# A change to a kernel

A Trainium2 kernel in raw Bass. Each change is traced through the code before it is run; then its result is given, and at the end why.

## The inputs

From the reference program:

~~~python
kernel_name = 'mk_pixart_seq_d1_seqx_r8_99ff40'
~~~

The reference program's inputs, by name, type and shape:

~~~text
x: float32 [8, 256, 128]
cond_1024: float32 [8, 128]
ctx_768: float32 [8, 1601, 96]
L0_xcond_ln1_w: float32 [128]
L0_xcond_ln1_b: float32 [128]
L0_xcond_g1_w: float32 [128, 128]
L0_xcond_g1_b: float32 [128]
L0_xcond_b1_w: float32 [128, 128]
L0_xcond_b1_b: float32 [128]
L0_xcond_ln2_w: float32 [128]
L0_xcond_ln2_b: float32 [128]
L0_xcond_g2_w: float32 [128, 128]
L0_xcond_g2_b: float32 [128]
L0_xcond_b2_w: float32 [128, 128]
L0_xcond_b2_b: float32 [128]
L0_xcond_sa_wq: float32 [128, 1024]
L0_xcond_sa_wkv: float32 [128, 2048]
L0_xcond_sa_wo: float32 [1024, 128]
L0_xcond_sa_bo: float32 [128]
L0_xcond_ca_lnc_w: float32 [96]
L0_xcond_ca_lnc_b: float32 [96]
L0_xcond_ca_wq: float32 [128, 1024]
L0_xcond_ca_wkv: float32 [96, 2048]
L0_xcond_ca_wo: float32 [1024, 128]
L0_xcond_ca_bo: float32 [128]
L0_xcond_ff_w1: float32 [128, 512]
L0_xcond_ff_b1: float32 [512]
L0_xcond_ff_w2: float32 [512, 128]
L0_xcond_ff_b2: float32 [128]
~~~

## The kernel

This version passes the check below. Parts that the changes do not touch are left out, as marked.

~~~python
from contextlib import ExitStack
import concourse.bass as bass
import numpy as np
from concourse import mybir
F32 = mybir.dt.float32
F32R = mybir.dt.float32r
ALU = mybir.AluOpType
ACT = mybir.ActivationFunctionType
AX = mybir.AxisListType
D = 128
DH = 64
PAIR = 2 * DH
N = 256
W = 2 * N
EPS = 1e-5
SCALE = DH ** -0.5
UNROLL = 4
# ... lines 18 to 24 stand in the diff
        self.lead = max(by for order in orders for _, _, by in order)
        self.lag = -min(by for order in orders for _, _, by in order)
        self.xuses = [w for w in self.pe if w[0] in xuses]
    @staticmethod
    def word(text):
        what, by = text.split("+") if "+" in text else (text, "0")
        name = what.rstrip("0123456789")
        return name, int("0" + what[len(name):]), int(by)
class Cross(Stage):
    def __init__(self, name, rows, keys, tile, chunk, pe, dve, act, pool, sp):
        super().__init__(name, pe, dve, act, pool, sp, ("q", "v", "sum", "o"))
        self.rows, self.keys, self.tile = rows, keys, tile
        self.tiles = [(a, min(tile, keys - a)) for a in range(0, keys, tile)]
        self.units = [list(range(a, min(a + 2, len(self.tiles)))) for a in range(0, len(self.tiles), 2)]
        cuts = list(range(0, keys, chunk))
        self.chunks = [(a, b - a) for a, b in zip(cuts, cuts[1:] + [keys])]
        self.vgroups = [list(range(a, min(a + 4, len(self.tiles)))) for a in range(0, len(self.tiles), 4)]
        self.width = keys + keys % 2
    def unit_of(self, key):
        return (key - 1) // (2 * self.tile)
    def chunk_of(self, c):
        last = self.tiles[self.units[c][-1]]
        return max(k for k, (a, _) in enumerate(self.chunks) if a < sum(last))
def block_kernel(nc, xT_in, cT_in, ctx_in, cols_in, cols96_in, ada_in, packs, w1_in, w2_in,
                 rope_in, ident_in, outT):
    T = xT_in.shape[1]
    B = T // N
    M = rope_in.shape[1] // 2 - N
    DC = cols96_in.shape[0]
    CT = -(-M // D)
    CW = CT * DC
    TAIL = M - (CT - 1) * D
    CG = -(-CT // 4)
    PAIRS = packs["sa"][0].shape[0]
    STEPS = B * PAIRS
    FF = w1_in.shape[1] // D
    LNC = 512
    NLN = T // LNC
# ... lines 63 to 70 stand in the diff
    CROSS = Cross("ca", DC, M, 124, 512,
                  "a4 k1+1 p2+-1 v3+-1 a5 n0 s4+-1 q+1 p3+-1 a6 s5+-1 p4+-1 v0 k2+1 n1 p5+-1 s6+-1 a0+1 v1 n2 s0 "
                  "a1+1 p6+-1 k3+1 v2 n3 s1 a2+1 sum+-1 k0+2 n4 s2 a3+1 p0 p1 o+-1 s3",
                  "am4 kc0+1 kt1+1 am5 qt+1 ka0+1 am6 qc+1 kl0+1 nm n0 kc1+1 ka1+1 kt2+1 kc2+1 n1 am0+1 kl1+1 ka2+1 am1+1 "
                  "kl2+1 kt3+1 am2+1 kc3+1 rc+-1 dv+-1 ka3+1 am3+1 kl3+1 ad+-1 kt0+2",
                  "e1+-1 e2+-1 kh3 e3+-1 ve3+-1 e4+-1 kh0+1 e5+-1 mr ve0 n0 qh+1 e6+-1 kh1+1 ve1 n1 e0 kh2+1 ve2 "
                  "oe+-1 n2",
                  "c4+-1 qa+1 c5+-1 cf+-1 c6+-1 ql+1 c1 c2 c3",
                  "w+2 k0+1 k1+1 q+1 wo k2+1 k3+1")
    assert B == PAIRS == 2 * UNROLL and LNC == 2 * N and T == GROUP * LNC
    assert all(B * M - b * (M - CW) >= 0 and (M - CW) * b + (512 - 4 * DC) * 3 <= TOK for b in range(B))
    with ExitStack() as ctx:
        def sb(name, shape, dt=F32):
            return ctx.enter_context(nc.sbuf_tensor(name, shape, dt))
        def sem(name):
            return ctx.enter_context(nc.semaphore(name))
        xT = sb("xT", [D, T])
        ainT = sb("ainT", [D, T])
        ctxT_all = sb("ctxT_all", [D, CTX])
        cols = sb("cols", [D, cols_in.shape[1]])
        cols96 = sb("cols96", [DC, 2])
        condT = sb("condT", [D, B])
        mod = sb("mod", [D, 4, B])
# ... lines 94 to 102 left out
        o_w = [sb(f"o_w{i}", [PAIR, D]) for i in range(PAIRS)]
# ... lines 104 to 109 left out
        QH, QL = ([sb(f"{name}{i}", [PAIR, N], F32R) for i in range(UNROLL)] for name in ("QH", "QL"))
# ... lines 111 to 122 left out
        oTs = [sb(f"oTs{i}", [PAIR, N]) for i in range(PAIRS)]
        csq = [rope[:, i * CW:(i + 1) * CW].rearrange("p (t c) -> p t c", c=DC) for i in range(2)]
        ctree = sb("ctree", [D, 2 * CT, DC // 2])
        cmean, cstd = sb("cmean", [D, B * CT]), sb("cstd", [D, B * CT])
        S = [ctx.enter_context(nc.psum_tensor(f"S{i}", [D, 2, W], F32)) for i in range(2)]
        PB = [ctx.enter_context(nc.psum_tensor(f"PB{i}", [D, 512], F32)) for i in range(3)]
        OB = ctx.enter_context(nc.psum_tensor("OB", [D, 512], F32))
        SP, MP, KB, XB = S[0], S[1], PB[0:2], PB[2]
# ... lines 131 to 137 left out
        modt = vpart(1, 2)[:, 0:4 * B].rearrange("p (k b) -> p k b", b=B)
# ... lines 139 to 153 left out
        class LayerNorm:
            def __init__(self, name, i, chunks, mean, var, spread, xc, sq, groups=None):
                self.i, self.chunks = i, chunks
                self.groups = groups or [list(range(len(chunks)))]
                self.group = [g for g, ks in enumerate(self.groups) for _ in ks]
                self.mean_bank, self.var_bank, self.spread_bank = mean, var, spread
                self.xc, self.sq = xc, sq
                self.mean = sem(name + "_mean")
                self.centred = sem(name + "_centred")
                self.squared = sem(name + "_squared")
                self.var = sem(name + "_var")
                self.std = sem(name + "_std")
                self.inv = sem(name + "_inverse")
                self.cast = sem(name + "_broadcast")
                self.unit = sem(name + "_unit")
                self.done = sem(name + "_done")
# ... lines 170 to 174 left out
        class ContextNorm:
            def __init__(self):
                self.load = [sem(f"ctx_loaded{b}") for b in range(B)]
                self.tree = sem("ctx_tree")
                self.mean = sem("ctx_mean")
                self.centred = sem("ctx_centred")
                self.squared = sem("ctx_squared")
                self.std = sem("ctx_std")
                self.inv = sem("ctx_inverse")
                self.unit = sem("ctx_unit")
                self.turned = sem("ctx_transposed")
                self.done = sem("ctx_done")
        class SelfSteps:
            def __init__(self, a):
                n = a.name
                self.w = [sem(f"{n}_weights_loaded{i}") for i in range(UNROLL)]
                self.wo = sem(n + "_wo_loaded")
                self.qk = sem(n + "_projected")
                self.t = sem(n + "_turned")
                self.c = sem(n + "_cosines")
                self.swap = [sem(f"{n}_swapped{i}") for i in range(SLOTS)]
                self.r = sem(n + "_rotated")
                self.h = sem(n + "_high")
                self.l = sem(n + "_low")
                self.v = sem(n + "_v_projected")
                self.ve = sem(n + "_v_read")
                self.a = sem(n + "_max_scores")
                self.am = sem(n + "_max")
                self.mr = [sem(f"{n}_max_rows{i}") for i in range(2)]
                self.s = sem(n + "_scores")
                self.e = sem(n + "_exp")
                self.pv = sem(n + "_pv")
                self.oe = sem(n + "_o_read")
                self.f = sem(n + "_fold")
                self.sum = sem(n + "_sum")
                self.inv = sem(n + "_sum_inverse")
                self.ot = sem(n + "_o_scaled")
                self.y = sem(n + "_y")
                self.added = sem(n + "_added")
        class CrossSteps:
            def __init__(self, a):
                n = a.name
                self.w = [sem(f"{n}_weights_loaded{i}") for i in range(UNROLL)]
                self.wo = [sem(f"{n}_wo_loaded{i}") for i in range(UNROLL)]
                self.qp = sem(n + "_q_projected")
                self.qt = sem(n + "_q_turned")
                self.qc = sem(n + "_q_cosines")
                self.qswap = [sem(f"{n}_q_swapped{i}") for i in range(2)]
                self.qa = sem(n + "_q_rotated")
                self.qh = sem(n + "_q_high")
                self.ql = sem(n + "_q_low")
                self.kp = sem(n + "_k_projected")
                self.kt = sem(n + "_k_turned")
                self.kc = sem(n + "_k_cosines")
                self.kswap = [sem(f"{n}_k_swapped{i}") for i in range(SLOTS)]
                self.ka = sem(n + "_k_rotated")
                self.kh = sem(n + "_k_high")
                self.kl = sem(n + "_k_low")
                self.vp = sem(n + "_v_projected")
                self.ve = sem(n + "_v_read")
                self.mp = sem(n + "_max_scores")
                self.am = sem(n + "_max_reduced")
                self.nm = sem(n + "_max")
                self.mr = [sem(f"{n}_max_rows{i}") for i in range(2)]
                self.s = sem(n + "_scores")
                self.e = sem(n + "_exp")
                self.pv = sem(n + "_pv")
                self.acc = sem(n + "_acc")
                self.fold = sem(n + "_fold")
                self.oe = sem(n + "_o_read")
                self.sum = sem(n + "_sum")
                self.inv = sem(n + "_sum_inverse")
                self.ot = sem(n + "_o_scaled")
                self.y = sem(n + "_y")
                self.added = sem(n + "_added")
        all_chunks = list(range(NLN))
        p_halves = [PR[0][:, 0], PR[0][:, 1], PR[1][:, 0], PR[1][:, 1]]
        LN1 = LayerNorm("ln1", 0, all_chunks, [SP[:, 0], SP[:, 1], MP[:, 0], MP[:, 1]], XB, [SP[:, 0], SP[:, 1]], p_halves,
# ... lines 253 to 259 left out
        LNL = LayerNorm("ln3_last", 1, all_chunks[-1:], [OB], XB, [OB], [turned[3]], [swapped[2]])
# ... lines 261 to 263 left out
        def run_steps(a, body, last=True):
            for j in range(-a.lead, STEPS + (a.lag if last else 0)):
# ... lines 266 to 268 left out
        def batch(J):
            return J // PAIRS
        def wait(eng, semaphore, value):
            if value > 0:
                eng.wait_ge(semaphore, value)
        def half(h):
            return slice(h * DH, (h + 1) * DH)
        a_ = CROSS
        NU, NK, NV = len(a_.units), len(a_.chunks), len(a_.vgroups)
        NM = 2 * NK - 1
        def in_order(order, do, ahead=()):
            def body(j):
                for what, k, by in order:
                    if 0 <= j + by < STEPS and (what, k, j + by) not in ahead:
                        do[what](j + by, k)
            return body
        def k_free(eng, J, c):
            wait(eng, x.s, times(J, NU) - 2 * NU + a_.unit_of(sum(a_.chunks[c])) + 1)
        def k_free_of_self(eng, J, c):
            if J < 2 and c < 2:
                wait(eng, z.s, STEPS - UNROLL + 2 * c + J + 1)
# ... lines 290 to 313 left out
        def q_bank(J):
            return MP[:, 0, 0:N] if J == 0 else XB[:, 0:N]
# ... lines 316 to 319 left out
        def last_step(words):
            def run(J, k):
                if J == STEPS - 1:
# ... lines 323 to 335 left out
        def last_self(do):
            return {"z" + w: (lambda k, w=w: do[w](STEPS - 1, k)) for w in do}
# ... lines 338 to 340 left out
        RAMP_PE = {61: "k0", 62: "k1 q0", 63: "k2"}
# ... lines 342 to 363 left out
        BLOCKS = [("sum", 0), ("sum", 1), ("var", 0), ("var", 1), ("sum", 2), ("sum", 3), ("var", 2), ("var", 3)]
# ... lines 365 to 370 left out
        def _(sp):
            def load_x(c):
                sp.dma_start(xT[:, c * LNC:(c + 1) * LNC], xT_in[:, c * LNC:(c + 1) * LNC]).then_inc(s_x[c], 16)
            load_x(0)
            for dst, source in ((condT, cT_in), (ada, ada_in), (cols, cols_in), (ident, ident_in)):
                sp.dma_start(dst[:], source).then_inc(s_const, 16)
            def self_weights(J, _):
                r = J % UNROLL
                kv, wq, _ = packs["sa"]
                wait(sp, z.v, J - UNROLL + 1)
                sp.dma_start(kv_w[r][:, :], kv[J % PAIRS]).then_inc(z.w[r], 16)
                sp.dma_start(q_w[r][:, :], wq[J % PAIRS]).then_inc(z.w[r], 16)
                if J == 0:
                    sp.dma_start(ropeq[:], rope_in[:, 2 * M:]).then_inc(s_ropeq, 16)
                    for c in range(1, NLN):
                        load_x(c)
                for b in (0, 1) if J == 0 else (J,) if 2 <= J < B else ():
                    sp.dma_start(ctxT_all[:, TOK + b * CW:TOK + (b + 1) * CW], ctx_in[:, b * CW:(b + 1) * CW]
                                 ).then_inc(cx.load[b], 16)
            def self_swap(J, _):
                i = J % SLOTS
                wait(sp, z.t, J + 1)
                for k in range(2):
                    sp.dma_start(swapped[i][k::2, :], turned[i][1 - k::2, :]).then_inc(z.swap[i], 16)
                if J == B:
                    sp.dma_start(cols96[:], cols96_in).then_inc(s_cols, 16)
                if J == 2:
                    for pair in range(PAIRS):
                        sp.dma_start(o_w[pair][:, :], packs["sa"][2][pair]).then_inc(z.wo, 16)
                if ROPE <= J < ROPE + 4:
                    lo, hi = ((J - ROPE + i) * M // 2 for i in range(2))
                    sp.wait_ge(cx.tree, tree_end("var", B // 2 - 1, 2))
                    sp.dma_start(rope[:, lo:hi], rope_in[:, lo:hi]).then_inc(s_rope, 16)
            run_steps(SELF, in_order(SELF.sp, {"w": self_weights, "x": self_swap}))
            def cross_weights(J, pair):
                r = J % UNROLL
                kv, wq, _ = packs["ca"]
                wait(sp, x.vp, times(J, NV) - (UNROLL - 1) * NV)
                if J < UNROLL:
                    wait(sp, z.v, STEPS - UNROLL + J + 1)
                sp.dma_start(kv_w[r][0:DC, :], kv[pair]).then_inc(x.w[r], 16)
                sp.dma_start(q_w[r][:, :], wq[pair]).then_inc(x.w[r], 16)
            def cross_out_weights(J, pair):
# ... lines 414 to 420 stand in the diff
                wait(sp, x.qt, times(J, 1) + 1)
                for k in range(2):
                    sp.dma_start(qswapped[i][k::2, :], qturned[i][1 - k::2, :]).then_inc(x.qswap[i], 16)
            def swap_k(J, c):
                w = a_.chunks[c][1]
                wait(sp, x.kt, times(J, NK) + c + 1)
                if J == 0:
                    wait(sp, z.r, STEPS - SLOTS + c + 1)
                for k in range(2):
                    sp.dma_start(swapped[c][k::2, 0:w], turned[c][1 - k::2, 0:w]).then_inc(x.kswap[c], 16)
            def cross_weights_of(J, _):
                cross_weights(J, J % PAIRS)
            def cross_out_weights_of(J, _):
                cross_out_weights(J, J % PAIRS)
            do = {"q": swap_q, "k": swap_k, "w": cross_weights_of, "wo": cross_out_weights_of}
            ramp = "w w+1 k0 k1 q k2 k3"
            run_ramp(ramp, do)
            run_steps(a_, in_order(a_.sp, do, ahead(ramp)))
            sp.wait_ge(x.ka, NK * STEPS)
            sp.dma_start(w1_sb[:, :], w1_in).then_inc(s_w1, 16)
            sp.dma_start(w2_sb[:, :], w2_in).then_inc(s_w1, 16)
            for c in range(NLN):
                sp.wait_ge(s_y, c + 1)
                sp.dma_start(outT[:, c * LNC:(c + 1) * LNC], xT[:, c * LNC:(c + 1) * LNC]
                             ).then_inc(s_out, 16)
            sp.wait_ge(s_out, 16 * NLN)
        @block.gpsimd
        def _(pool):
# ... lines 449 to 456 left out
            def tree(what, g, piece):
                at = tree_end(what, g, 0)
                out = (cmean if what == "sum" else cstd)[:, 2 * g * CT:2 * (g + 1) * CT].rearrange(
                    "p (t a) -> p t a", a=1)
                if piece < 2:
                    b = 2 * g + piece
                    wait(pool, cx.tree, at)
                    if what == "sum":
# ... lines 465 to 469 left out
                    half = DC // 2
                    pool.tensor_tensor(ctree[:, piece * CT:(piece + 1) * CT, :], source[:, :, 0:half],
                                       source[:, :, half:DC], ALU.add).then_inc(cx.tree, 1)
# ... lines 473 to 478 left out
                if piece == 5:
# ... lines 480 to 483 left out
                    if what == "sum":
# ... lines 485 to 503 left out
            def pieces(what, g):
                return [(what, g, piece) for piece in range(6 if what in ("sum", "var") else 4)]
# ... lines 506 to 512 left out
            def self_attention(do):
                agenda = [p for block in (("sum", 1), ("centre", 1), ("var", 0), ("var", 1), ("sum", 2), ("centre", 2),
                                          ("scale", 0), ("scale", 1), ("sum", 3), ("centre", 3), ("var", 2), ("var", 3))
# ... lines 516 to 536 left out
                def fold(J, _):
                    P = PR[J % 4]
                    wait(pool, z.e, J + 1)
                    wait(pool, z.sum, J - 1)
# ... lines 541 to 543 left out
            def cross_words():
# ... lines 545 to 556 left out
                def accumulate(J, c):
# ... lines 558 to 560 left out
                    if c == 1:
                        wait(pool, x.sum, times(J, 1))
# ... lines 563 to 576 left out
            for p in pieces("sum", 0):
# ... lines 578 to 582 left out
        def _(act):
            def copy(out, in_):
                return act.activation(out, in_, ACT.Copy)
            def norm(ln, by=""):
# ... lines 587 to 595 left out
                def affine(k):
                    wait(act, ln.unit, k + 1)
                    for h in range(2):
                        b = 2 * ln.chunks[k] + h
                        ins = act.activation(ainT[:, b * N:(b + 1) * N], ln.xc[k][:, h * N:(h + 1) * N],
                                             ACT.Identity, scale=mod[:, 2 * ln.i, b:b + 1],
                                             bias=mod[:, 2 * ln.i + 1, b:b + 1])
                    ins.then_inc(ln.done, 1)
                return {by + "square": square, by + "root": root, by + "out": affine}
            def self_attention(do):
# ... lines 606 to 613 left out
                def rows_of_max(J, _):
                    wait(act, z.am, J + 1)
# ... lines 616 to 622 left out
                def read_o(J, _):
                    wait(act, z.pv, J + 1)
                    wait(act, z.ot, J - 1)
# ... lines 626 to 657 left out
                words = {"ln": in_first(FIRST_ACT, norm(LN1)), "cn": context_squares, "ca": context_out, "h": high_parts, "ve": read_v, "mr": rows_of_max,
                                                    "e": exponentials, "oe": read_o}
                run_steps(SELF, in_order(SELF.act, words))
            def cross_words():
# ... lines 662 to 671 left out
                def read_v(J, g):
# ... lines 673 to 676 left out
                    copy(Vb[J % 2][0:w, ts[0]:ts[-1] + 1, :],
                         XB[0:w, 0:len(ts) * PAIR].rearrange("p (t n) -> p t n", n=PAIR)).then_inc(x.ve, 1)
# ... lines 679 to 689 left out
                def read_o(J, _):
                    wait(act, x.pv, times(J, NU) + NU)
                    wait(act, x.ot, times(J, 1))
# ... lines 693 to 695 left out
            def cross(do):
# ... lines 697 to 703 left out
                def gelu(n):
                    f = n % FF
                    act.wait_ge(s_h, n + 1)
                    if n == 0:
                        act.wait_ge(x.kl, NK * STEPS)
# ... lines 709 to 711 left out
                run_words("e1 e2 e3 ve3 out0 e4 out1 e5 out2 e6 g0 g1 oe0 g2 g3 g4 g5 g6 g7 bsquare0 g8 broot0 g9 g10 g11 bout0 "
                          "g12 g13 g14 g15", of(do, STEPS - 1), norm(LN3), norm(LNL, "b"), {"g": gelu})
# ... lines 714 to 725 left out
        def _(dve):
            def adaln_vectors(i):
                dve.wait_ge(s_ada_mm, 1)
                n = 4 * i
                dve.tensor_scalar(modt[:, 2 * i, :], OB[:, 16 * i:16 * i + B], cols[:, 4 * i + 2:4 * i + 3],
                                  1.0, ALU.add, ALU.add).then_inc(s_mod, 1)
                dve.tensor_scalar(modt[:, 2 * i + 1, :], OB[:, 16 * i + 8:16 * i + 8 + B],
# ... lines 733 to 755 left out
            def add_to_x(x_b, bank, bias):
                if bias is None:
                    return dve.tensor_tensor(x_b, x_b, bank, ALU.add)
                return dve.scalar_tensor_tensor(out=x_b, in0=bank, scalar=cols[:, bias:bias + 1], in1=x_b,
                                                op0=ALU.add, op1=ALU.add)
            def self_attention(do):
                def turn(J, _):
# ... lines 763 to 765 left out
                    wait(dve, z.qk, J + 1)
                    wait(dve, z.swap[i], J // SLOTS * 32)
                    wait(dve, z.r, J - SLOTS + 1)
                    dve.tensor_tensor(halves(turned[i][:, :]), halves(KB[J % 2][:, :]), both(ropeq[:, N:2 * N]), ALU.mult
                                      ).then_inc(z.t, 1)
                def cosines(J, _):
                    wait(dve, z.t, J + 1)
                    bank = halves(KB[J % 2][:, :])
                    dve.tensor_tensor(bank, bank, both(ropeq[:, 0:N]), ALU.mult).then_inc(z.c, 1)
                def rotate(J, _):
                    i = J % SLOTS
                    wait(dve, z.c, J + 1)
                    wait(dve, z.swap[i], J // SLOTS * 32 + 32)
                    wait(dve, z.l, J - 1)
                    dve.tensor_tensor(QK[J % 2][:, :], KB[J % 2][:, :], swapped[i][:, :], ALU.add).then_inc(z.r, 1)
                def maximum(J, _):
                    wait(dve, z.a, J + 1)
                    wait(dve, z.mr[J % 2], J // 2 * 32)
                    dve.tensor_reduce(nmx[J % 2][:, :, :], MP[:, :, :].rearrange("p h (t n) -> p h t n", n=N), AX.X, ALU.max,
                                      negate=True).then_inc(z.am, 1)
                def invert(J, _):
                    wait(dve, z.sum, J + 1)
                    dve.reciprocal(XB[:, 0:N], XB[:, 0:N]).then_inc(z.inv, 1)
# ... lines 789 to 802 stand in the diff
                    if J == 43:
                        first["inverse"](0)
                    if J == 44:
                        first["unit"](0)
                    if J in INVERSES:
                        g = 2 * INVERSES[J]
                        columns = slice(g * 2 * CT, (g + 2) * 2 * CT)
                        wait(dve, cx.std, g // 2 + 1)
                        dve.reciprocal(cstd[:, columns], cstd[:, columns]).then_inc(cx.inv, 1)
                first = norm(LNF)
                words = {"ln": in_first(FIRST_DVE, {**norm(LN1), "ada": adaln_vectors}), "n": in_ramp(RAMP_DVE, do), "cn": context_inverse, "t": turn, "c": cosines, "r": rotate, "am": maximum,
                                                    "rc": invert, "dv": divide, "ad": add}
                run_steps(SELF, in_order(SELF.dve, words), False)
                return words
            def cross_words():
                def turn_q(J, _):
                    i = J % 2
                    wait(dve, x.qp, times(J, 1) + 1)
                    wait(dve, x.qswap[i], J // 2 * 32)
                    wait(dve, x.qa, times(J, 1) - 1)
                    dve.tensor_tensor(qturned[i][:, :], q_bank(J), ropeq[:, N:2 * N], ALU.mult).then_inc(x.qt, 1)
# ... lines 824 to 828 left out
                def turn_k(J, c):
# ... lines 830 to 832 left out
                    if J == 0:
                        wait(dve, s_rope, 16 * 4)
                        wait(dve, z.swap[c], STEPS // SLOTS * 32)
# ... lines 836 to 856 left out
                def reduce_max(J, u):
# ... lines 858 to 862 left out
                    if u == NM - 1:
                        dve.tensor_reduce(mxc[:, :, :, c].rearrange("p t h -> p h t"),
                                          MP[:, :, :].rearrange("p h (t n) -> p h t n", n=N)[:, :, :, 0:w], AX.X,
                                          ALU.max).then_inc(x.am, 1)
                    else:
                        dve.tensor_reduce(mxc[:, t, :, c:c + 1], MP[:, :, 0:w], AX.X, ALU.max).then_inc(x.am, 1)
                def maximum(J, _):
                    wait(dve, x.am, times(J, NM) + NM)
# ... lines 871 to 874 left out
                def invert(J, _):
                    wait(dve, x.sum, times(J, 1) + 1)
                    dve.reciprocal(XB[:, 0:N], XB[:, 0:N]).then_inc(x.inv, 1)
                def divide(J, _):
# ... lines 879 to 881 left out
                    dve.tensor_tensor(oT[:, :], oraw[:, :], XB[:, 0:N], ALU.mult).then_inc(x.ot, 1)
                def add(J, _):
                    wait(dve, x.y, times(J, 1) + 1)
                    wait(dve, x.added, times(J, 1))
                    x_b = xT[:, batch(J) * N:batch(J) * N + N]
                    add_to_x(x_b, XB[:, 0:N], 9 if J % PAIRS == 0 else None).then_inc(x.added, 1)
                do = {"qt": turn_q, "qc": cosines_q, "kt": turn_k, "kc": cosines_k, "ka": rotate_k, "kl": low_k,
                      "am": reduce_max, "nm": maximum, "rc": invert, "dv": divide, "ad": add}
                return do
            def cross(do, words):
# ... lines 892 to 896 left out
                def add_ff(c):
                    dve.wait_ge(s_f, (c + 1) * FF)
                    add_to_x(xT[:, c * LNC:(c + 1) * LNC], ff_out[c], 10).then_inc(s_y, 1)
                run_words("inverse unit0 unit1 unit2 rc0 dv0 ad0 y0 bcentre0 binverse0 y1 bunit0 y2 y3",
                          of(do, STEPS - 1), norm(LN3), norm(LNL, "b"), {"y": add_ff})
# ... lines 902 to 908 left out
        def _(pe):
            def norm(ln, by=""):
# ... lines 911 to 914 left out
                def variance(k):
# ... lines 916 to 918 left out
                    for t in range(GROUP):
                        ins = pe.matmul(ln.var_bank[:, at + t:at + t + 1], ln.sq[k % 2][:, t * D:(t + 1) * D],
                                        meanw[:, 0:1], start=True, stop=True)
                    ins.then_inc(ln.var, 1)
                def spread(k):
# ... lines 924 to 926 left out
                    for t in range(GROUP):
                        ins = pe.matmul(ln.spread_bank[k % len(ln.spread_bank)][:, t * D:(t + 1) * D],
                                        lnrstd_[:, at + t:at + t + 1].broadcast_to([D, D]), ident[:, :],
                                        start=True, stop=True)
                    ins.then_inc(ln.cast, 1)
                return {by + "mean": mean, by + "var": variance, by + "spread": spread}
            RAMP = ("a0 zsum0 zp0 a1 mean0 mean1 k3 a2 zo0 a3 var0 a4 k0+1 var1 mean2 v0 a5 v1 var2 a6 spread0 spread1 "
                    "k1+1 spread2 q+1 s0 v2 s1 p0 s2 p1 v3")
            def x_uses(a, first=()):
                names = [w[0] for w in a.xuses]
                uses = [w for w in first if w[0] in names and w[0::2] != ("q", 0)]
                for j in range(-a.lead, STEPS + a.lag):
                    uses += [(w, k, j + by) for w, k, by in a.xuses
                             if 0 <= j + by < STEPS and (w, k, j + by) not in first]
                return uses
            def x_free(uses, readers, J, word):
                for what, k, K in reversed(uses[:uses.index((*word, J))]):
                    semaphore, value = readers[what]
                    value = value(K, k)
                    if value is not None:
# ... lines 947 to 954 stand in the diff
                    bank, x_b = KB[J % 2], ainT[:, batch(J) * N:batch(J) * N + N]
                    loaded(J)
                    if J % (2 * PAIRS) == 0:
                        pe.wait_ge(LN1.done, J // (2 * PAIRS) + 1)
                    wait(pe, z.ve, J - 1)
                    for part, weights in enumerate((q_w[J % UNROLL], kv_w[J % UNROLL])):
                        for h in range(2):
                            ins = pe.matmul(bank[half(h), part * N:(part + 1) * N], weights[:, half(h)], x_b,
                                            start=True, stop=True)
                    ins.then_inc(z.qk, 1)
                def project_v(J, _):
                    loaded(J)
                    wait(pe, z.r, J + 1)
                    for t in range(2):
                        at = batch(J) * N + t * D
                        for h in range(2):
                            ins = pe.matmul(KB[J % 2][half(h), t * PAIR:(t + 1) * PAIR],
                                            ainT[:, at + h * DH:at + (h + 1) * DH],
                                            kv_w[J % UNROLL][:, PAIR:2 * PAIR], start=True, stop=True)
                    ins.then_inc(z.v, 1)
                def max_scores(J, _):
                    wait(pe, z.h, J + 1)
                    wait(pe, z.am, J)
                    for t in range(2):
                        for h in range(2):
                            ins = pe.matmul(MP[:, h, t * N:(t + 1) * N], high(J, 0, 0, N)[half(h), t::2],
                                            high(J, 1, 0, N)[half(h)], start=True, stop=True)
                    ins.then_inc(z.a, 1)
                def scores(J, _):
                    wait(pe, z.l, J + 1)
                    wait(pe, z.mr[J % 2], J // 2 * 32 + 32)
                    wait(pe, z.e, J)
                    for t in range(2):
                        lo, hi = t * D, t * D + D
                        terms = ((high(J, 1, lo, hi), high(J, 0, 0, N)), (low(J, 1, lo, hi), high(J, 0, 0, N)),
                                 (high(J, 1, lo, hi), low(J, 0, 0, N)), (share[:, :], MX[J % 2][:, :]))
                        for n, (keys, queries) in enumerate(terms):
                            for h in range(2):
                                ins = pe.matmul(SP[:, h, t * N:(t + 1) * N], keys[half(h)], queries[half(h)],
                                                start=(n == 0), stop=(n == len(terms) - 1))
                    ins.then_inc(z.s, 1)
                def transposes(J, _):
                    if J in TURNS:
                        b, g = TURNS[J] // CG, TURNS[J] % CG
                        wait(pe, cx.unit, 2 * b + 2)
                        wait(pe, z.oe, J)
                        for k, t in enumerate(range(4 * g, min(4 * g + 4, CT))):
                            w = D if t < CT - 1 else TAIL
                            ins = pe.matmul(OB[0:DC, k * D:k * D + w], tokens(b)[0:w, t, :], ident[0:w, 0:w],
                                            start=True, stop=True)
# ... lines 1005 to 1011 stand in the diff
                    if J in FIRST:
                        wait(pe, {"mean": LNF.centred, "var": LNF.std, "spread": LNF.unit}[FIRST[J]], 1)
                    wait(pe, cx.done, turns_before(J + 1))
                    wait(pe, z.ve, J + 1)
                    wait(pe, z.e, J + 1)
                    for t in range(2):
                        for h in range(2):
                            ins = pe.matmul(OB[half(h), 0:N], VS(J)[:, t, half(h)],
                                            PR[J % 4][:, h, t * N:(t + 1) * N], start=(t == 0), stop=(t == 1))
                    ins.then_inc(z.pv, 1)
                def sums(J, _):
                    wait(pe, z.f, J + 1)
                    x_free(uses, readers, J, ("sum", 0))
                    for h in range(2):
# ... lines 1026 to 1039 stand in the diff
                def mean(c):
                    pe.wait_ge(s_x[c], 16)
                    ln1["mean"](c)
                words = {"ln": in_first(FIRST_PE, {**ln1, "mean": mean}), "qk": project, "v": project_v, "a": max_scores, "s": scores, "p": products,
                         "sum": sums, "o": output, "ct": transposes, "n": in_ramp(RAMP_PE, do)}
                run_steps(SELF, in_order(SELF.pe, words), False)
                return words
            def cross_words():
                uses = x_uses(a_, ahead(*RAMP_PE.values(), RAMP))
                readers = {"q": (x.qc, lambda K, k: K + 1), "v": (x.ve, lambda K, k: K * NV + k + 1),
                           "sum": (x.ot, lambda K, k: K + 1),
                           "o": (x.added, lambda K, k: K + 1)}
                def loaded(J):
                    wait(pe, x.w[J % UNROLL], J // UNROLL * 32 + 32)
                def project_q(J, _):
                    loaded(J)
                    if J == 0:
                        pe.wait_ge(LNF.done, 1)
                        wait(pe, z.am, STEPS)
                    else:
                        if J % (2 * PAIRS) == 0:
                            pe.wait_ge(LN2.done, J // (2 * PAIRS))
                        x_free(uses, readers, J, ("q", 0))
                    for h in range(2):
                        ins = pe.matmul(q_bank(J)[half(h), :], q_w[J % UNROLL][:, half(h)],
                                        ainT[:, batch(J) * N:batch(J) * N + N], start=True, stop=True)
                    ins.then_inc(x.qp, 1)
                def project_k(J, c):
                    lo, w = a_.chunks[c]
                    at = batch(J) * M + lo
                    loaded(J)
                    wait(pe, x.kl, times(J, NK) + c - 1)
                    if J == 0 and c < 2:
                        wait(pe, z.ve, STEPS - 1 + c)
                        pe.wait_ge(cx.done, c + 1)
                    elif J % PAIRS == 0:
                        pe.wait_ge(cx.done, batch(J) * CG + c + 1)
                    for h in range(2):
                        ins = pe.matmul(KB[c % 2][half(h), 0:w], kv_w[J % UNROLL][0:DC, half(h)],
                                        ctxT_all[0:DC, at:at + w], start=True, stop=True)
                    ins.then_inc(x.kp, 1)
# ... lines 1081 to 1087 stand in the diff
                        lo += batch(J) * M
                        for a, b in ((0, DH), (DH, w)):
                            ins = pe.matmul(XB[a:b, k * PAIR:(k + 1) * PAIR], ctxT_all[0:DC, lo + a:lo + b],
                                            kv_w[J % UNROLL][0:DC, PAIR:2 * PAIR], start=True, stop=True)
                    ins.then_inc(x.vp, 1)
                def max_scores(J, u):
                    (lo, w), last = a_.chunks[u // 2], u == NM - 1
                    w += w % 2
                    wait(pe, x.kh, times(J, NK) + u // 2 + 1)
                    wait(pe, x.am, times(J, NM) + u)
                    if u == 0:
                        wait(pe, x.qh, times(J, 1) + 1)
                    if u == 0 and J == 0:
                        wait(pe, x.qc, 1)
                    if u == 0 and J == 1:
                        wait(pe, LN2.unit, NLN - 1)
                    for t in range(2) if last else (u % 2,):
                        for h in range(2):
                            at = t * N if last else 0
                            ins = pe.matmul(MP[:, h, at:at + w], QH[J % UNROLL][half(h), t::2],
                                            KH[J % 2][half(h), lo:lo + w], start=True, stop=True)
                    ins.then_inc(x.mp, 1)
                def scores(J, c):
# ... lines 1111 to 1118 left out
                    for k, t in enumerate(a_.units[c]):
# ... lines 1120 to 1122 left out
                        for n, (keys, queries) in enumerate(terms):
                            for h in range(2):
                                ins = pe.matmul(SP[0:w, h, k * N:(k + 1) * N], keys[half(h)], queries[half(h), :],
                                                start=(n == 0), stop=(n == len(terms) - 1))
                    ins.then_inc(x.s, 1)
                def products(J, c):
# ... lines 1129 to 1134 left out
                    for k, t in enumerate(a_.units[c]):
                        w = a_.tiles[t][1]
                        for h in range(2):
                            ins = pe.matmul(OB[half(h), 0:N], Vb[J % 2][0:w, t, half(h)],
                                            P_of(J, c)[0:w, h, k * N:(k + 1) * N], start=(t == 0),
                                            stop=(t == len(a_.tiles) - 1))
                    ins.then_inc(x.pv, 1)
                def sums(J, _):
                    wait(pe, x.acc, times(J, NU) + NU)
                    x_free(uses, readers, J, ("sum", 0))
                    for h in range(2):
                        ins = pe.matmul(XB[half(h), 0:N], onesw[0:a_.tile, :], psum_acc[0:a_.tile, h, 0:N],
                                        start=True, stop=True)
                    ins.then_inc(x.sum, 1)
                def output(J, _):
                    r = J % UNROLL
                    wait(pe, x.wo[r], J // UNROLL * 16 + 16)
                    wait(pe, x.ot, times(J, 1) + 1)
                    x_free(uses, readers, J, ("o", 0))
                    for h in range(2):
                        ins = pe.matmul(XB[half(h), 0:N], o_w[r][:, half(h)], oT[:, :], start=True, stop=True)
                    ins.then_inc(x.y, 1)
                do = {"q": project_q, "k": project_k, "v": project_v, "a": max_scores,
                      "s": scores, "p": products, "sum": sums, "o": output}
                return do
            def cross(do, words):
                others = norm(LN2)
# ... lines 1162 to 1168 stand in the diff
                    others["var"](k)
                def ramp_spread(k):
                    pe.wait_ge(x.am, NM)
                    others["spread"](k)
                run_ramp(RAMP, do, last_self(words), {"mean": ramp_mean, "var": ramp_variance, "spread": ramp_spread})
                chunks_mean = norm(LN3)
                def mean(k):
                    pe.wait_ge(x.kl, NK * STEPS - 1 + k % 2)
                    chunks_mean["mean"](k)
                def variance(k):
                    pe.wait_ge(x.am, NM * STEPS)
                    chunks_mean["var"](k)
                do["n"] = last_step(([{"mean": mean, "var": variance}],
                                     ["mean0", "mean1", "mean2 var0", "var1", "var2"]))
                run_steps(a_, in_order(a_.pe, do, ahead(*RAMP_PE.values(), RAMP)), False)
                def hidden(n):
                    c, f = n // FF, n % FF
                    if n == 0:
                        pe.wait_ge(s_w1, 32)
                        pe.wait_ge(LN3.unit, NLN - 1)
                    if c < NLN - 1:
# ... lines 1190 to 1192 left out
                    if n == 2:
                        pe.wait_ge(x.e, NU * STEPS)
# ... lines 1195 to 1205 left out
                def last_mean(_):
                    pe.wait_ge(x.oe, STEPS)
                    pe.wait_ge(x.added, STEPS)
                    last["mean"](0)
                run_words("v3 p2 spread0 s4 p3 spread1 s5 p4 spread2 s6 p5 h0 h1 p6 h2 f0 h3 sum0 f1 h4 f2 h5 f3 "
                          "o0 h6 f4 h7 bmean0 f5 h8 f6 bvar0 h9 f7 h10 f8 bspread0 h11 f9 f10 h12 f11 h13 h14 f12 "
                          "h15 f13 f14 f15", of(do, STEPS - 1), {"spread": chunks_mean["spread"]},
# ... lines 1213 to 1217 left out
            def ada_products(_):
                pe.wait_ge(s_const, 16 * 4)
                for i in range(4):
                    ins = pe.matmul(OB[:, 8 * i:8 * i + B], ada[:, i * D:(i + 1) * D], condT[:, :], start=True,
                                    stop=True)
                ins.then_inc(s_ada_mm, 1)
# ... lines 1224 to 1228 left out
def kernel(**inputs):
# ... lines 1230 to 1232 left out
    B, n, D_ = a["x"].shape
# ... lines 1234 to 1252 left out
    arrays = {
        "xT": a["x"].transpose(2, 0, 1).reshape(D_, B * n),
        "condT": a["cond_1024"].T,
        "ctx": np.pad(a["ctx_768"], ((0, 0), (0, tiles * D_ - M), (0, 0))).reshape(B, tiles, D_, -1)
# ... lines 1257 to 1265 left out
    for p in ("sa", "ca"):
        for name, w in zip(("kv", "wq", "wo"), packs(p)):
# ... lines 1268 to 1271 left out
    out = nc.dram_tensor("outT_dram", (D_, B * n), F32, kind="ExternalOutput").ap()
# ... lines 1273 to 1276 left out
    return r.results[0]["outT_dram"].reshape(D_, B, n).transpose(1, 2, 0)
~~~

## The check

Each version is built for the chip and then run in the instruction-level simulator with its race detector on. The run must end, and the outputs must be finite and agree with the reference within bounds. A version can fail by a data race, a semaphore race, a deadlock, NaN or inf, wrong values, a read of memory that it has not written, or a refusal by the build. The simulator fills memory that was never written with NaN and refuses most reads of bytes that still belong to an earlier tile.

## Change 1, to the kernel above

~~~diff
--- before.py
+++ after.py
@@ -18,7 +18,7 @@
 GROUP = 4
 SLOTS = 4
 class Stage:
-    def __init__(self, name, pe, dve, act, pool, sp, xuses=("sum", "o")):
+    def __init__(self, name, pe, dve, act, pool, sp, xuses=("sum",)):
         self.name = name
         orders = [[self.word(w) for w in text.split()] for text in (pe, dve, act, pool, sp)]
         self.pe, self.dve, self.act, self.pool, self.sp = orders
@@ -63,8 +63,8 @@
     CTX = B * M + 56
     TOK = CTX - B * CW
     SELF = Stage("sa",
-                 "qk+3 ln+3 p+-1 sum+-1 v+2 s a+2 ct o+-1 n",
-                 "c+2 ln+2 am+1 r+2 t+3 rc+-1 dv+-1 ad+-1 cn n",
+                 "qk+3 ln+3 o+-2 p+-1 sum+-1 v+2 s a+2 ct n",
+                 "c+2 ad+-2 ln+2 am+1 r+2 t+3 rc+-1 dv+-1 cn n",
                  "mr+1 ve+2 e ca cn ln+3 h+3 oe",
                  "f cp l+3 cc+3 cq",
                  "w+4 x+3")
@@ -414,7 +414,7 @@
                 r = J % UNROLL
                 wait(sp, x.y, times(J, 1) - UNROLL + 1)
                 if J < UNROLL:
-                    wait(sp, z.y, B)
+                    wait(sp, z.y, STEPS // 2)
                 sp.dma_start(o_w[r][:, :], packs["ca"][2][pair]).then_inc(x.wo[r], 16)
             def swap_q(J, _):
                 i = J % 2
@@ -789,14 +789,15 @@
                 def divide(J, _):
                     wait(dve, z.inv, J + 1)
                     wait(dve, z.oe, J + 1)
-                    wait(dve, z.y, batch(J))
+                    wait(dve, z.y, (J - PAIRS) // 2 + 1)
                     dve.tensor_tensor(oTs[J % PAIRS][:, :], oraws[J % 2][:, :], XB[:, 0:N], ALU.mult
                                       ).then_inc(z.ot, 1)
                 def add(J, _):
-                    if J % PAIRS == PAIRS - 1:
-                        wait(dve, z.y, batch(J) + 1)
+                    if J % 2:
+                        wait(dve, z.y, J // 2 + 1)
+                        wait(dve, z.added, J // 2)
                         x_b = xT[:, batch(J) * N:batch(J) * N + N]
-                        add_to_x(x_b, XB[:, 0:N], 8).then_inc(z.added, 1)
+                        add_to_x(x_b, XB[:, N:2 * N], 8 if J % PAIRS == 1 else None).then_inc(z.added, 1)
                 def context_inverse(J, _):
                     if J == 40:
                         first["centre"](0)
@@ -947,8 +948,7 @@
                         return wait(pe, semaphore, value)
             def self_attention(do):
                 uses = x_uses(SELF)
-                readers = {"sum": (z.ot, lambda K, k: K + 1),
-                           "o": (z.added, lambda K, k: batch(K) + 1 if K % PAIRS == PAIRS - 1 else None)}
+                readers = {"sum": (z.ot, lambda K, k: K + 1)}
                 def loaded(J):
                     wait(pe, z.w[J % UNROLL], J // UNROLL * 32 + 32)
                 def project(J, _):
@@ -1005,7 +1005,7 @@
                         ins.then_inc(cx.turned, 1)
                     if J in FIRST:
                         wait(pe, z.oe, J)
-                        wait(pe, z.added, 2)
+                        wait(pe, z.added, PAIRS)
                         first[FIRST[J]](0)
                 def products(J, _):
                     wait(pe, z.oe, J)
@@ -1026,14 +1026,15 @@
                         ins = pe.matmul(XB[half(h), 0:N], onesw[:, :], added_up(J)[:, h, :], start=True, stop=True)
                     ins.then_inc(z.sum, 1)
                 def output(J, _):
-                    if J % PAIRS == PAIRS - 1:
-                        wait(pe, z.wo, 16 * PAIRS)
+                    if J % 2:
+                        if J == 1:
+                            wait(pe, z.wo, 16 * PAIRS)
+                        wait(pe, z.added, J // 2)
                         wait(pe, z.ot, J + 1)
-                        x_free(uses, readers, J, ("o", 0))
-                        for p in range(PAIRS):
+                        for p in (J % PAIRS - 1, J % PAIRS):
                             for h in range(2):
-                                ins = pe.matmul(XB[half(h), 0:N], o_w[p][:, half(h)], oTs[p][:, :],
-                                                start=(p == 0), stop=(p == PAIRS - 1))
+                                ins = pe.matmul(XB[half(h), N:2 * N], o_w[p][:, half(h)], oTs[p][:, :],
+                                                start=(p % 2 == 0), stop=(p % 2 == 1))
                         ins.then_inc(z.y, 1)
                 first = norm(LNF)
                 ln1 = norm(LN1)
@@ -1081,7 +1082,7 @@
                 def project_v(J, g):
                     loaded(J)
                     if J == 0:
-                        wait(pe, z.added, B)
+                        wait(pe, z.added, STEPS // 2)
                     x_free(uses, readers, J, ("v", g))
                     for k, t in enumerate(a_.vgroups[g]):
                         lo, w = a_.tiles[t]
@@ -1162,7 +1163,7 @@
                 def ramp_mean(k):
                     pe.wait_ge(z.e, STEPS)
                     if k == NLN - 2:
-                        pe.wait_ge(z.added, B)
+                        pe.wait_ge(z.added, STEPS // 2)
                     others["mean"](k)
                 def ramp_variance(k):
                     pe.wait_ge(z.oe, STEPS)
~~~

### Trace

1. The hunks, in order.
- `xuses` default drops `"o"`: SELF's list of XB uses holds only `sum`.
- SELF orders: PE `o+-1` becomes `o+-2`, placed before `p+-1 sum+-1`; DVE `ad+-1` becomes `ad+-2`, placed after `c+2`.
- `cross_out_weights`: `z.y` wait goes from B to `STEPS // 2`.
- `divide`: `z.y` wait becomes `(J - PAIRS) // 2 + 1`. `add` runs on odd J, waits on `z.y` and `z.added`, reads `XB[:, N:2 * N]`, bias 8 when `J % PAIRS == 1`.
- `readers` loses `"o"`.
- `transposes`: `z.added` wait goes from 2 to PAIRS.
- `output` runs on odd J, two pairs each, into `XB[half(h), N:2 * N]`; `x_free` is removed, a `z.added` wait is added, `z.wo` is waited only at J == 1.
- Cross `project_v` and `ramp_mean`: `z.added` wait goes from B to `STEPS // 2`.

2. Constants. The assert gives B = PAIRS = 8, so STEPS = 64, N = 256, T = 2048. XB is `PB[2]`, `[128, 512]` fp32: 2048 bytes per partition, one bank. Columns 0:256 and 256:512 lie in that same bank. `lag` for SELF becomes 2. PE and DVE call `run_steps(SELF, ..., False)`, so j runs up to 63.

3. Counts. Odd J from 1 to 63 gives 32 increments of `z.y` and 32 of `z.added`, equal to `STEPS // 2`. In `add`, J = 1 waits `z.y` >= 1, J = 33 waits 17, J = 63 waits 32. In `divide`, J = 8 overwrites `oTs[0]` and waits `z.y` >= 1, which is `output(1)`, the reader of `oTs[0]` and `oTs[1]`. J = 9 waits (1 // 2) + 1 = 1, J = 10 waits 2, J = 63 waits 28, which is `output(55)` reading `oTs[6]` and `oTs[7]`. `z.added` >= 8 is four adds for each of batches 0 and 1, the 512 columns of chunk 0. The counts agree.

4. Values and operands. `output(1)` takes p in (0, 1), `output(7)` p in (6, 7); start on the even p, stop on the odd one. h = 0 writes partitions 0:64 and h = 1 writes 64:128, so the two groups sit in different quadrants. MATMULs run in program order, so no `sums` matmul falls between start and stop. A later `start=True` from `sums` clears bits only, not data. The bias enters at J = 1, 9, ..., once per batch. `add_to_x` has one PSUM input, with `cols` as scalar, and `output` writes those columns before `add` reads them.

5. Can the new order deadlock? `output(1)` stands at PE trip j = 3 and waits `z.wo` >= 128. SP issues those eight DMAs in `self_swap(2)`, at SP trip -1, behind `z.t` >= 3; `turn(2)` needs `project(2)` from PE trip -1, which is earlier. `output(J)` waits `z.ot` >= J + 1 from `divide(J)` at DVE trip J + 1, fed by `sums(J)` at PE trip J + 1. `add(J)` at DVE trip J + 2 needs `output(J)`, third word of PE trip J + 2, after `project(J + 5)`. That waits `z.ve` >= J + 4, from ACT `ve+2` at trip J + 1, fed by `project_v(J + 3)` at PE trip J + 1. No cycle shows in the printed lines.

6. The removed `x_free` and the bank. The Trainium skill, page "PSUM — Partial Sum Buffer", states that two engines on one bank × quadrant at the same time collide even on disjoint columns, and that guards go by bank, not by address. So each PE write to XB must be ordered against each DVE access to XB.
- `output(J)` against `invert(J)` and `divide(J)`: `wait(pe, z.ot, J + 1)` follows `divide(J)`, which follows `invert(J)` through `z.inv`. Ordered.
- `output(J)` against `add(J - 2)`: `wait(pe, z.added, J // 2)`; J = 3 waits 1. Ordered.
- `add(J)` against `invert(J + 1)`: same engine, disjoint columns.
- `add(J)` against `sums(J + 1)`: this one needs a trace.

7. `add(1)` against `sums(2)`. PE trip 3 runs `qk6`, `ln`, `o1`, `p2`, `sum2`. DVE trip 3 runs `c5`, `ad1`, then later `rc2`, `dv2`. `add(1)` starts once `z.y` >= 1 and reads XB columns 256:512 on all 128 partitions. `sums(2)` writes `XB[half(h), 0:N]`, also all four quadrants. Does any PE wait between `o1` and `sum2` follow `add(1)`?
- `sums`: `wait(pe, z.f, 3)` and `x_free`. With only `sum` in `uses`, the previous use is `sum` of J = 1, so the wait is `z.ot` >= 2, from `divide(1)` at DVE trip 2, before `add(1)`.
- `z.f` >= 3 is Pool `fold(2)` at Pool trip 2, behind `z.e` >= 3 and `z.sum` >= 1; `sums(0)` and the ACT trip 2 exponentials precede trip 3.
- `products(2)`: `z.oe` >= 2 (ACT trip 1), `z.ve` >= 3 (ACT trip 0), `z.e` >= 3 (ACT trip 2), `cx.done`. None names `z.added`.
- In the passing code the `"o"` reader made the following `sums` wait on `z.added`; that entry is gone and `sums` receives nothing in its place.

Could an earlier-trip ACT or Pool word depend on `add(1)`? ACT trip 2 holds `mr3`, `ve4`, `e2`, `h5`, `oe2`: these hang on `maximum(3)` at DVE trip 2, PE trip 2, `rotate(5)` at DVE trip 3 and `products(2)`. `h5` and `oe2` come after `e2`, and no wait of `p2` or `sum2` needs them. Pool's `l+3` at trip 1 is J = 4, tied to `rotate(4)` at DVE trip 2. The rest of `fold` and the exponentials are left out. By the printed lines, nothing puts `add(1)` before `sums(2)`, and `add(1)` does not wait on `z.sum` >= 3 either.

8. Timing and recurrence. After `o1`, PE has only the four `products` matmuls before `sums(2)`, while DVE must finish `c5`, then read 256 columns from PSUM. The windows are close and unordered. The same pair returns at `add(33)` with `sums(34)` and at `add(61)` with `sums(62)`, 31 times inside the loop. The bytes are disjoint, so the fault is a bank conflict, not an overwrite of shared data.

9. Remaining places. `LN1` and `LNL` take XB as variance bank; their column offsets and waits are left out. With j ending at 63, `o+-2` reaches `output(61)`; J = 62 is even and empty, and `RAMP` holds `zo0` for J = 63, so the PE count reaches 32. The DVE ramp string that must hold the last `add` is left out. `o_w` is reloaded behind `z.y` >= 32, after the last self `output`, and cross `project_v(0)` writes XB behind `z.added` >= 32. Cross `q+1` in `RAMP` writes XB later on PE than `v0`, behind the same wait.

10. Weighing. Counts, bias, accumulation flags and operand legality hold, and no wait cycle was found. The one fault from printed lines is the unordered pair of step 7: the PE write of `sums(J + 1)` and the DVE read of `add(J)` in the single bank XB, first at J = 1, with no ordering on any schedule. A pass remains possible only if the check treats disjoint columns of one bank as independent. The forecast is a data race in the form of a PSUM bank conflict.

Verdict before the run: it fails with a data race (chance of passing: 22 in 100).

### Result

The version failed with a data race.

~~~text
PsumBankConflict: PSUM bank conflict (core 0): PE WRITE(PB2) and the earlier DVE READ(PB2) both use PSUM bank 6, partitions 0-31, and nothing orders them: the earlier instruction is DVE instruction #44 and engine PE is only synchronized with DVE instructions through #42.
Prior Instruction I-9371 : DVE TensorScalarPtr wait:S[sa_y]>=1 out=[dt.float32@xT_set:[[2048, 128], [1, 256]]] in=[dt.float32@PB2_set+256:[[512, 128], [1, 256]], dt.float32@cols_set+8:[[16, 128], [1, 1]], dt.float32@xT_set:[[2048, 128], [1, 256]]] op0=AluOpType.add reverse0=False op1=AluOpType.add reverse1=False apply_transpose=False is_tensor_scalar_addr=False is_scalar_tensor_tensor=True is_tensor_tensor_scan=False negate_second_output=False  update:S[sa_added]++1
Current Instruction I-16133 :  PE Matmult wait:S[sa_o_scaled]>=2 out=[dt.float32@PB2_set:[[512, 64], [1, 256]]] in=[dt.float32@psum_acc_set:[[1024, 128], [1, 256]], dt.float32@onesw_set:[[64, 128], [1, 64]]] start_tensor_calc=True stop_tensor_calc=True tile_size=(128, 64) tile_position=(0, 0) 
~~~

## Trying a fix

Step 7 of the trace found this fault. DVE #44, waiting on `sa_y` >= 1, is `add(1)` reading `PB2_set+256`. The PE `Matmult` waiting on `sa_o_scaled` >= 2 is `sums(2)`, and PE is synchronized only through #42. `sums` can itself wait on `z.added`, since it is the next PE write to XB.

~~~diff
--- before.py
+++ after.py
@@ -1022,4 +1022,5 @@
                 def sums(J, _):
                     wait(pe, z.f, J + 1)
+                    wait(pe, z.added, J // 2)
                     x_free(uses, readers, J, ("sum", 0))
                     for h in range(2):
~~~

Before `sums(J)`, PE has issued `output` for every odd step below J, which makes J // 2 adds; `sums(2)` waits for one, `sums(62)` and `sums(63)` for 31. On DVE, `add(J - 1)` precedes `invert(J)` in the same trip, so the printed orders form no cycle. The new wait holds PE until DVE has finished the previous trip, including left-out `cn` and `n` words, so a deadlock there remains the main risk, a small one. Chance of passing: 85 in 100.

The patched version passed the check.

The run confirms that ordering `sums(J)` behind the earlier adds removes the conflict and that no wait in the left-out `cn` and `n` words closes a cycle; the patched version was not run on a chip. The patch cures the fault and keeps the change's columns and pairwise outputs. It gives up the overlap of `sums(J + 1)` with `add(J)`. In `sums(J)` at odd J the wait adds nothing, because `sums(J - 1)` already waited for the same count.

## Why change 1 failed

The rule that decides the case is in the Trainium skill, page "PSUM — Partial Sum Buffer": two engines on one bank × quadrant need an order even on disjoint columns. Before the change, the `"o"` entries in `xuses` and `readers` made the `sums` after a batch's `output` wait on `z.added`.

On a chip an overlap raises `PSUM_COLLISION` and colliding reads mostly return wrong data, by the same page; not run.

The trace in hindsight. Steps 6 and 7 decided the case, and both hold: step 6 set the bank rule, and step 7 found the unordered pair. The count of 31 pairs holds: odd J from 1 to 61. Step 7 rested on left-out lines of `fold` and the exponentials; the message settles that none of them orders the pair. Step 10's doubt is settled: the check counts disjoint columns of one bank as a conflict. The pass of the patched version bears out the counts of step 3 and the absence of a wait cycle in step 5, and no fault showed in the left-out lines that step 9 names for `LN1` and the DVE ramp.

To carry over. When a matmul output moves to spare columns of a PSUM bank that another matmul also writes, and its entry leaves the bank's wait list, check that each PE write to that bank × quadrant is still ordered, by its own wait or through others, after the last read or write there by another engine, and that the other engine's next access is ordered after the PE write. Disjoint columns in one bank × quadrant give no order.
